# A change to a kernel

A Trainium2 kernel in Tile. Each change is traced through the code before it is run; then its result is given, and at the end why.

## The inputs

From the reference program:

~~~python
kernel_name = 'mk_macaron_d2_jaxref_r8_4ce686'
~~~

The reference program's inputs, by name, type and shape:

~~~text
L0_attn_x: float32 [16, 512, 128]
L0_attn_Wq_down: float32 [128, 1024]
L0_attn_Wk_down: float32 [128, 1024]
L0_attn_Wv_down: float32 [128, 1024]
L0_attn_Wq_up_c: float32 [64, 4]
L0_attn_Wq_up_e: float32 [64, 4]
L0_attn_Wk_up_c: float32 [64, 4]
L0_attn_Wk_up_e: float32 [64, 4]
L0_attn_Wv_up: float32 [64, 8]
L0_attn_Wc: float32 [128, 128]
L0_ffn_gamma_light: float32 [128]
L0_ffn_wq_light: float32 [128, 512]
L0_ffn_wkv_light: float32 [128, 1024]
L0_ffn_wo_light: float32 [512, 128]
L0_ffn_q_routing_token: float32 [128]
L0_ffn_kv_routing_token: float32 [128]
L0_ffn_gamma_heavy: float32 [128]
L0_ffn_wq_heavy: float32 [128, 512]
L0_ffn_wkv_heavy: float32 [1024, 128]
L0_ffn_wo_heavy: float32 [512, 128]
L1_attn_in_proj_weight: float32 [384, 128]
L1_attn_in_proj_bias: float32 [384]
L1_attn_logit_scale: float32 [16, 1, 1]
L1_attn_head_scale: float32 [16, 1, 1]
L1_attn_out_w: float32 [128, 128]
L1_attn_out_b: float32 [128]
L1_ffn_router_weight: float32 [64, 128]
L1_ffn_expert_bias: float32 [64]
L1_ffn_w1: float32 [64, 128, 64]
L1_ffn_w2: float32 [64, 64, 128]
L1_ffn_sw1: float32 [256, 128]
L1_ffn_sw2: float32 [128, 256]
~~~

## The kernel

This version passes the check below. Parts that the changes do not touch are left out, as marked.

~~~python
import math
from contextlib import ExitStack, contextmanager
import concourse.bass as bass
import concourse.tile as tile
from concourse.ap import dram_disjoint_views
from concourse import mybir
from concourse.masks import make_identity
from concourse._compat import with_exitstack
F32 = mybir.dt.float32
FR = mybir.dt.float32r
BF = mybir.dt.bfloat16
I32 = mybir.dt.int32
# ... lines 13 to 16 left out
AX = mybir.AxisListType
PSUM = bass.MemoryType.PSUM
DRAM = bass.MemoryType.DRAM
ET = mybir.EngineType
# ... lines 21 to 26 stand in the diff
T = 512
NW = T // P
D = 128
EPS = 1e-5
def spread(lists, shares=None):
    shares = shares or [1.0] * len(lists)
    todo = sorted(((k + 0.5) / len(l) * shares[i], i, k) for i, l in enumerate(lists) for k in range(len(l)))
    for _, i, k in todo:
        lists[i][k]()
class Kern:
    def __init__(self, tc, ctx, A, out, stop=6):
# ... lines 38 to 41 left out
        self.dram = ctx.enter_context(tc.tile_pool(name="dram", bufs=1, space=DRAM))
# ... lines 43 to 45 left out
    def ordered(self, *engines):
        traced = self.nc.cur_bb.bb.instructions
        last = traced[-1]
        yield
        traced = self.nc.cur_bb.bb.instructions
        start = next(k for k in reversed(range(len(traced))) if traced[k] is last) + 1
# ... lines 52 to 61 left out
    def psum(self, tag, bufs, shape=(P, 512), dt=F32):
        self.n += 1
        return self.ps.tile(list(shape), dt, tag=tag, name=f"{tag}_{self.n}", bufs=bufs)
    def t(self, pool, shape, dt, tag, bufs=None):
        self.n += 1
        return pool.tile(list(shape), dt, tag=tag, name=f"{tag}_{self.n}", bufs=bufs)
# ... lines 68 to 75 left out
    def setup(self):
        nc, tc, A = self.nc, self.tc, self.A
        c = self.const
        self.ident = c.tile([P, P], F32, name="ident")
        make_identity(nc, self.ident)
        nc.scalar.preload_act_table_set("natural_log_exp_and_others")
        self.x = []
        for b in range(NB):
# ... lines 84 to 86 left out
            self.x.append(xb)
    def stats(self, bs, rms, ws=range(NW)):
        nc = self.nc
        tiles = [(b, w) for b in bs for w in ws]
        n = len(tiles)
        st = self.t(self.sm, [P, n, 6], F32, f"st{n}", 2)
        mv = self.t(self.sm, [P, n, 2], F32, f"mv{n}")
        for i, (b, w) in enumerate(tiles):
# ... lines 95 to 97 left out
        v = self.t(self.sm, [P, k, n], F32, f"v{k}{n}")
        y = self.t(self.sm, [P, k, n], F32, f"y{k}{n}")
        z = self.t(self.sm, [P, k, n], F32, f"z{k}{n}")
        nc.vector.tensor_scalar(v[:, 0, :], mv[:, :, 1], EPS, None, op0=ALU.add)
        if rms:
            u = self.t(self.sm, [P, n], F32, f"u{n}")
            nc.vector.reciprocal(u, v[:, 0, :])
            nc.vector.tensor_mul(u, u, mv[:, :, 1])
            nc.vector.tensor_scalar(v[:, 1, :], u, 1e-24 / D, 2.0 ** 40, op0=ALU.max, op1=ALU.mult)
# ... lines 107 to 110 left out
        nc.vector.tensor_scalar(z, z, -0.5, 1.5, op0=ALU.mult, op1=ALU.add)
        nc.vector.tensor_mul(y, y, z)
        mean, rstd = mv[:, :, 0], y[:, 0, :]
        if not rms:
            return mean, rstd, None
        cs = self.t(self.sm, [P, n], F32, f"cs{n}")
        nc.vector.scalar_tensor_tensor(cs, rstd, 2.0 ** 20, y[:, 1, :], op0=ALU.mult, op1=ALU.mult)
        su = self.t(self.sm, [P, n], F32, f"su{n}")
        nc.vector.scalar_tensor_tensor(su, v[:, 1, :], 2.0 ** -20, y[:, 1, :], op0=ALU.mult, op1=ALU.mult)
        return mean, cs, su
    def ffn_weights(self):
        nc, tc, A, c = self.nc, self.tc, self.A, self.const
        self.W = {}
        with tc.tile_pool(name="wprep", bufs=2, reuse_waits="tile") as wp:
            for kind in ("light", "heavy"):
# ... lines 126 to 131 left out
                nc.vector.tensor_scalar(wq, wq, gam, 0.125, op0=ALU.mult, op1=ALU.mult)
# ... lines 133 to 137 left out
                for g in range(2):
                    pq = self.psum("s", 2, (64, 512))
# ... lines 140 to 151 left out
                else:
# ... lines 153 to 156 left out
                    for g in range(2):
                        pv = self.psum("s", 2)
# ... lines 159 to 167 left out
                for g in range(2):
                    pm = self.psum("s", 2)
# ... lines 170 to 208 left out
    def ffn_front(self, st, b):
        nc = self.nc
        L = {}
        def norm():
            mean, cs, su = self.stats([b], True)
            L["xh"] = xh = self.t(self.pool, [P, NW, D], F32, "pr", 4)
            for w in range(NW):
                nc.vector.tensor_scalar(xh[:, w, :], self.x[b][:, w, :], mean[:, w:w + 1], cs[:, w:w + 1], op0=ALU.subtract, op1=ALU.mult)
            nc.sync.dma_start(st["xd"][b * T:(b + 1) * T, :].rearrange("(w p) d -> p w d", p=P), xh)
            for r in range(2):
                nc.vector.tensor_copy(st["su"][:, r, b * NW:(b + 1) * NW], su)
        def turn():
            pt = self.psum("tr", 2)
            for w in range(NW):
                nc.tensor.transpose(pt[:, w * P:(w + 1) * P], L["xh"][:, w, :], self.ident)
            L["xT"] = self.t(self.pool, [P, T], F32, "pT", 3)
            nc.scalar.copy(L["xT"], pt)
# ... lines 226 to 233 left out
    def route(self, st):
# ... lines 235 to 237 left out
        bank = self.psum("sm", 1)
        steps = []
        def begin():
            nc.tensor.transpose(bank[:, 0:P], st["su"].rearrange("p r t -> p (r t)"), self.ident)
            R["s"] = self.t(p, [P, P], F32, "rt_s", 1)
            nc.vector.tensor_mul(R["s"], st["s"], bank[:, 0:P])
            R["mx"] = self.t(p, [P, 1], F32, "rt_mx", 1)
            nc.vector.tensor_reduce(R["mx"], R["s"], axis=AX.X, op=ALU.max)
        def begin2():
            pm = bank[0:1, P:2 * P]
# ... lines 248 to 277 left out
        def keys():
            key = self.t(p, [P, P], F32, "rt_key", 1)
# ... lines 280 to 315 left out
        steps = [begin, begin2, begin3]
# ... lines 317 to 321 left out
    def soft(self, U, nh, nk, tag):
# ... lines 323 to 326 left out
        sm = self.t(self.sm, [P, nh], F32, f"{tag}sm")
# ... lines 328 to 337 left out
    def turn(self, pr):
        nc = self.nc
        pt = self.psum("tr", 2)
        for i in range(4):
            nc.tensor.transpose(pt[:, i * P:(i + 1) * P], pr[:, i * P:(i + 1) * P], self.ident)
        pT = self.t(self.pool, [P, 512], F32, "pT", 3)
        nc.vector.tensor_copy(pT, pt)
        return pT
    def pf(self):
        return self.psum("pj", 2, (P, D))
    def light(self, st, b):
        nc = self.nc
        W = self.W["light"]
        L = {}
        def begin():
            xh = self.t(self.pool, [P, NW, D], F32, "xhat2", 2)
            nc.sync.dma_start(xh, st["xd"][b * T:(b + 1) * T, :].rearrange("(w p) d -> p w d", p=P))
            pt = self.psum("tr", 2)
            for w in range(NW):
                nc.tensor.transpose(pt[:, w * P:(w + 1) * P], xh[:, w, :], self.ident)
            L["xT"] = (self.t(self.pool, [P, T], FR, "xTh", 2), self.t(self.pool, [P, T], FR, "xTl", 2))
            self.split(L["xT"][0], L["xT"][1], pt)
            L["v"] = {}
        def proj_v(w):
            tw = slice(w * P, (w + 1) * P)
            pv = self.psum("pj", 2)
# ... lines 364 to 366 left out
        def proj_t(g, h):
            if h == 0:
                L["t", g] = (self.t(self.pool, [P, 4, T], FR, "th", 2), self.t(self.pool, [P, 4, T], FR, "tl", 2))
            pj = self.psum("pj", 2)
# ... lines 371 to 377 left out
        def unit(g, w):
# ... lines 379 to 385 left out
            def turn():
                U["pT"] = self.turn(U["p"])
            def av():
# ... lines 389 to 399 left out
            def out():
                if g == 0 or w % 2 == 0:
                    return
                for w1 in (w - 1, w):
                    pf = self.pf()
# ... lines 405 to 409 left out
    def heavy(self, st, b):
        nc = self.nc
        W = self.W["heavy"]
        L = {}
        def begin():
            loc, gix, sel = st["routed"]
            xg = self.t(self.pool, [P, 3, D], F32, "xg", 3)
            for i, col in enumerate((gix[:, 0, b:b + 1], gix[:, 0, 16 + b:17 + b], gix[:, 1, 16 + b:17 + b])):
                nc.gpsimd.indirect_dma_start(xg[:, i, :], None, st["xd"], bass.IndirectOffsetOnAxis(col, axis=0))
            L["xg"] = xg
            L["oh"] = self.t(self.pool, [P, T], F32, "xhat2", 2)
            nc.vector.tensor_scalar(L["oh"], self.iota, loc[:, b:b + 1], None, op0=ALU.is_equal)
# ... lines 422 to 431 left out
        def proj_v(j):
            pv = self.psum("pj", 2)
# ... lines 434 to 436 left out
        def proj_t(g):
            pj = self.psum("pj", 2)
# ... lines 439 to 449 left out
        def unit(g):
# ... lines 451 to 455 left out
            def turn():
                U["pT"] = self.turn(U["p"])
            def av():
                if g == 0:
                    L["po"] = self.psum("o", 1)
                for j in range(2):
                    for e in range(2):
                        h = 2 * g + e
                        nc.tensor.matmul(L["po"][64 * e:64 * e + 64, g * P:(g + 1) * P], L["v"][j][:, h * 64:(h + 1) * 64],
                                         U["pT"][:, (2 * e + j) * P:(2 * e + j + 1) * P], start=(j == 0), stop=(j == 1))
                if g == 3:
                    L["at"] = self.t(self.pool, [P, 512], F32, "at", 1)
                    nc.vector.tensor_copy(L["at"], L["po"])
            def out():
# ... lines 470 to 472 left out
                pf = self.pf()
# ... lines 474 to 478 left out
            def add():
# ... lines 480 to 488 left out
    def pipeline(self, parts):
# ... lines 490 to 493 left out
        steps = []
# ... lines 495 to 499 left out
    def ffn(self, tag, gated=False):
        nc, tc = self.nc, self.tc
        with tc.tile_pool(name=f"ffn{tag}", bufs=1, reuse_waits="tile") as self.pool, tc.tile_pool(name=f"ffns{tag}", bufs=3, reuse_waits="tile") as self.sm, self.banks(f"ffn{tag}"):
# ... lines 503 to 564 left out
    def attn(self):
# ... lines 566 to 568 left out
        with tc.tile_pool(name="attn", bufs=1, reuse_waits="tile") as p, tc.tile_pool(name="attns", bufs=3, reuse_waits="tile") as self.sm, self.banks("attn"):
# ... lines 570 to 586 left out
            S = {}
            def front(b):
                L = {}
                def norm():
                    mean, rstd, _ = self.stats([b], False)
                    L["xn"] = self.t(p, [P, NW, D], F32, "xn", 1)
                    for w in range(NW):
                        nc.vector.tensor_scalar(L["xn"][:, w, :], self.x[b][:, w, :], mean[:, w:w + 1], rstd[:, w:w + 1], op0=ALU.subtract, op1=ALU.mult)
                def turn():
                    pt = self.psum("pj", 2)
                    for w in range(NW):
                        nc.tensor.transpose(pt[:, w * P:(w + 1) * P], L["xn"][:, w, :], self.ident)
                    L["x"] = (self.t(p, [P, T], FR, "axh", 1), self.t(p, [P, T], FR, "axl", 1))
                    self.split(L["x"][0], L["x"][1], pt)
                    L["f"] = self.t(p, [P, 2, T], F32, "qk", 1)
                def project(i, m):
                    pa = self.psum("pj", 2)
                    self.mm3(pa, self.AW["qk"[i], m], L["x"])
                    f = L["f"][:, i, :]
                    if m == 0:
                        nc.vector.tensor_mul(f, pa, self.rope[:, 0, :])
                    else:
                        r = self.t(p, [P, T], F32, "rot", 1)
                        nc.vector.tensor_mul(r, pa, self.rope[:, 1, :])
                        nc.gpsimd.tensor_add(f, f, r)
                def project_v():
                    pv = self.psum("pj", 2)
                    for w in range(NW):
                        tw = slice(w * P, (w + 1) * P)
                        self.mm3(pv[:, tw], (L["x"][0][:, tw], L["x"][1][:, tw]), self.AW["v", 0])
                    L["vs"] = self.t(p, [P, NW, NH, 8], F32, "vs", 4)
                    nc.scalar.copy(L["vs"], pv.rearrange("p (w h d) -> p w h d", w=NW, d=8))
# ... lines 619 to 634 left out
            def load(b, hf):
                u = (2 * b + hf) % NS
                Q, K = qs[u], ks[u]
                hs = slice(HH * hf, HH * hf + HH)
                pq, pk = (S[b]["pd"][i].rearrange("i (d h) t -> (i d) h t", d=8)[:, hs, :].rearrange("r h t -> r (h t)") for i in range(2))
                q, k = Q.rearrange("p h t -> p (h t)"), K.rearrange("p h t -> p (h t)")
                nc.sync.dma_start(k[64:80], pk[8:16].unsqueeze(0).to_broadcast([2, 8, HH * T]))
                nc.sync.dma_start(q[64:96], pq[8:24].unsqueeze(0).to_broadcast([2, 16, HH * T]))
                nc.sync.dma_start(k[80:96], pk[0:8].unsqueeze(0).to_broadcast([2, 8, HH * T]))
                nc.sync.dma_start(q[96:112], pq[0:16])
                nc.sync.dma_start(k[96:112], pk[8:24])
            def load_v(b, hf):
                nc.gpsimd.tensor_copy(va[hf][:, :, :, 0:8], S[b]["vs"][:, :, HH * hf:HH * hf + HH, :])
            def maxima(b, hf):
# ... lines 649 to 651 left out
                steps = []
# ... lines 653 to 665 left out
                def last():
                    pm = self.psum("pj", 2, (32, P))
                    nc.tensor.transpose(pm, mx.rearrange("p h i -> p (h i)"), self.ident)
                    mh = self.t(p, [32, P], BF, "mh", 2)
                    ml = self.t(p, [32, P], BF, "ml", 2)
                    nc.vector.tensor_copy(mh, pm)
                    nc.vector.tensor_sub(ml, pm, mh)
                    for row, src in ((112, mh), (113, ml)):
                        nc.sync.dma_start(Q[row:row + 1].rearrange("o h (i q) -> o (h i) q", i=NW), src)
                return steps, last
            def values(b, hf):
# ... lines 677 to 690 left out
                def av(hg, j):
                    if j == 0:
                        o["po", hg] = self.psum("o", 1)
                    for e in range(4):
                        mm(o["po", hg][32 * e:32 * e + 32, j * P:T], V[:, j, 4 * hg + e, :], o[hg, j, e], start=(j == 0), stop=(j == NW - 1))
                def norm(hg):
                    o["yT", hg] = self.t(p, [P, T], F32, "yT", 2)
                    nc.scalar.copy(o["yT", hg], o["po", hg])
                def norm2(hg):
                    pq = self.psum("pj", 2)
                    for i in range(NW):
                        nc.tensor.transpose(pq[:, i * P:(i + 1) * P], o["yT", hg][:, i * P:(i + 1) * P], self.ident)
                    rc = self.t(p, [P, 16], F32, "rc", 2)
                    nc.vector.reciprocal(rc, pq.rearrange("p (g d) -> p g d", d=32)[:, :, 8])
# ... lines 705 to 707 left out
                    nc.vector.tensor_mul(S[b]["Y"][:, :, g0:g0 + 32].rearrange("p i (h d) -> p i h d", d=8),
                                         pq.rearrange("p (i h d) -> p i h d", i=NW, d=32)[:, :, :, 0:8],
                                         rc.rearrange("p (i h) -> p i h", i=NW).unsqueeze(3).to_broadcast([P, NW, 4, 8]))
                steps, late = [], []
                for hg in range(2):
                    for j in range(NW):
                        per = 4 // (NW - j) if j >= 2 else 1
                        steps += [lambda e0=e0, hg=hg, j=j, per=per: exps(hg, j, e0, per) for e0 in range(0, 4, per)]
                        late.append([lambda hg=hg, j=j: av(hg, j)] + ([lambda hg=hg: norm(hg)] if j == NW - 1 else []))
                        if len(late) > LAG:
                            steps += late.pop(0)
                return steps, sum(late, []) + [lambda: norm2(0)], [lambda: norm2(1)]
            def back(b):
                L = S[b]
                def turn():
                    pt = self.psum("pj", 2)
                    for i in range(NW):
                        nc.tensor.transpose(pt[:, i * P:(i + 1) * P], L["Y"][:, i, :], self.ident)
                    L["YT"] = self.t(p, [P, T], F32, "YT", 1)
                    nc.vector.tensor_copy(L["YT"], pt)
                def out():
                    pf = self.psum("pj", 2)
                    for i in range(NW):
                        mm(pf[:, i * P:(i + 1) * P], L["YT"][:, i * P:(i + 1) * P], self.wc, start=True, stop=True)
                    xv = self.x[b].rearrange("p w d -> p (w d)")
                    nc.vector.tensor_add(xv, xv, pf)
                return [turn, out]
            units = [(b, hf) for b in range(NB) for hf in range(2)]
            nu = len(units)
            with self.ordered(*ORD):
                for f in front(0):
                    f()
                for hf in range(2):
                    load(0, hf)
                load_v(0, 0)
                ms, last = maxima(0, 0)
                spread([ms + [last], front(1)])
                load(1, 0)
                ms, last = maxima(0, 1)
                spread([ms + [last], front(2)])
                tail, fr = [], []
                for k, (b, hf) in enumerate(units):
                    vs, l1, l2 = values(b, hf)
                    if k + 3 < nu:
                        load(*units[k + 3])
                    if k + 1 < nu:
                        tail.append(lambda: load_v(*units[k + 1]))
                    if hf == 0:
                        fr = front(b + 3) if b + 3 < NB else []
                    lists, shares = [vs, fr[5 * hf:5 * hf + 5], tail], [1.0, 1.0, 0.6]
                    if k + 2 < nu:
                        ms, last = maxima(*units[k + 2])
                        lists += [ms, [last]]
                        shares += [0.8, 1.8]
                    spread(lists, shares)
                    tail = l1 + l2 + (back(b) if hf == 1 else [])
                for f in tail:
                    f()
    def attn1_weights(self, p):
# ... lines 767 to 775 left out
        self.bo = p.tile([P, D], F32, name="bo")
        nc.sync.dma_start(self.bo, A["L1_attn_out_b"].rearrange("(o e) -> o e", o=1).to_broadcast([P, D]))
# ... lines 778 to 784 stand in the diff
        for k in range(2):
            nc.vector.tensor_copy(self.wiT[:, k * D:(k + 1) * D].rearrange("p (d h) -> p h d", d=8), pt[:, k, :].rearrange("p (h d) -> p h d", d=8))
            nc.vector.tensor_copy(self.bqk[:, k * D:(k + 1) * D].rearrange("p (d h) -> p h d", d=8), self.bi[:, k * D:(k + 1) * D].rearrange("p (h d) -> p h d", d=8))
        nc.vector.tensor_copy(self.wiT[:, 2 * D:], pt[:, 2, :])
        nc.vector.tensor_scalar(self.woT, pt[:, 3, :], hs, None, op0=ALU.mult)
# ... lines 790 to 794 left out
        nc.vector.tensor_scalar(self.qkf[:, 0, :], ls, 2.0 ** 20, None, op0=ALU.mult)
        nc.vector.memset(self.qkf[:, 1, :], 2.0 ** 20)
        self.identb1 = p.tile([P, P], BF, name="identb1")
        nc.vector.tensor_copy(self.identb1, self.ident)
    def attn1(self, gated=False):
        nc, tc = self.nc, self.tc
        mm = nc.tensor.matmul
        NS, CH, H = 3, 256, 16
        NC = NB * T // CH
        LEAD = 8
        with tc.tile_pool(name="attn1", bufs=1, reuse_waits="tile") as p, tc.tile_pool(name="attn1s", bufs=2, reuse_waits="tile") as self.sm, self.banks("attn1"):
            qh = [p.tile([P, H, 2, 2, 64], BF, name=f"qh{i}") for i in range(2)]
            kh = [p.tile([P, H, 2, 64], BF, name=f"kh{i}") for i in range(2)]
            kb = [p.tile([P, H, 2, 2, 64], BF, name=f"kb{i}") for i in range(NS)]
            qp = [p.tile([P, H, 2, 64], BF, name=f"qp{i}") for i in range(NS)]
            vb = [p.tile([P, 2, H, 32], F32, name=f"vb{i}") for i in range(NS)]
            tb = [p.tile([P, 4, 2, 2, 2, 64], BF, name=f"tb{i}") for i in range(2)]
            self.attn1_weights(p)
            cod = self.t(p, [P, 3, 2, 64], F32, "sq", 3)
# ... lines 814 to 830 left out
                nc.gpsimd.memset(vb[i][64:128, :, :, 24:25], 1.0)
            for i in range(2):
# ... lines 833 to 849 stand in the diff
            def front(c):
                L = {}
                steps = []
# ... lines 853 to 859 stand in the diff
                        f3 = L["f"].rearrange("p t k d h -> p (t k) d h")
# ... lines 861 to 875 stand in the diff
                    nc.vector.tensor_mul(y, y, z)
                    nc.vector.tensor_mul(y.rearrange("p (t e) -> p t e", t=2), y.rearrange("p (t e) -> p t e", t=2), self.qkf.rearrange("p k h -> p (k h)").unsqueeze(1).to_broadcast([P, 2, 32]))
                    nc.gpsimd.tensor_mul(f3, f3, y.rearrange("p (t h) -> p t h", t=4).unsqueeze(2).to_broadcast([P, 4, 8, H]))
                def parts(i):
                    f4 = L["f"].rearrange("p t k d h -> p t k (d h)")
                    L["p", i] = self.t(p, [P, 2, 2, P], BF, f"part1{i}", (3, 2)[i])
                    nc.scalar.copy(L["p", i], f4)
                    if i == 0:
                        nc.gpsimd.tensor_sub(f4, f4, L["p", 0])
                    else:
                        L["p", 2] = self.t(p, [P, 2, 2, P], BF, "part12", 2)
                        nc.gpsimd.tensor_sub(L["p", 2], f4, L["p", 1])
                def turn(i):
# ... lines 889 to 895 stand in the diff
                    blk = {0: 2, 1: 1, 2: 3}[i]
                    if i == 0:
# ... lines 898 to 903 left out
                def store():
                    pp = self.t(self.dram, [4, 2, 8, H, 2 * 64], BF, "pp", 6)
                    pb = self.t(self.dram, [4, 2, 8, H, 2 * 2 * 64], BF, "pb", 6)
# ... lines 907 to 914 stand in the diff
                nc.sync.dma_start(qh[u][r].rearrange("p h t g e -> p (h t g e)"), pb[0].rearrange("g d h e -> (g d) (h e)"))
                nc.sync.dma_start(kh[u][r].rearrange("p h t e -> p (h t e)"), pp[3].rearrange("g d h e -> (g d) (h e)"))
            def load(c):
# ... lines 918 to 921 left out
                pq = pp.rearrange("i g d h e -> (i g d) (h e)")
                pk = pb.rearrange("i g d h e -> (i g d) (h e)")
                nc.sync.dma_start(q[0:64], pq[16:48].unsqueeze(0).to_broadcast([2, 32, H * 128]))
                nc.sync.dma_start(q[64:96], pq[0:32])
                nc.sync.dma_start(k[0:32], pk[32:48].unsqueeze(0).to_broadcast([2, 16, H * 256]))
                nc.sync.dma_start(k[32:64], pk[16:32].unsqueeze(0).to_broadcast([2, 16, H * 256]))
# ... lines 928 to 934 stand in the diff
                    r = slice(64 * g, 64 * g + 64)
                    nc.vector.tensor_add(vb[u][r, :, :, 16 * g:16 * g + 8], pv[r].rearrange("p t (h d) -> p t h d", d=8),
                                         self.bi[r, 256:384].rearrange("p (h d) -> p h d", d=8).unsqueeze(1).to_broadcast([64, 2, H, 8]))
            def maxima(c):
                u, v, r = c % NS, c // 2 % 2, slice(64 * (c % 2), 64 * (c % 2) + 36)
                mx = self.t(p, [P, H, 2], F32, "mx1", 2)
                steps = []
                def step(h):
# ... lines 943 to 945 left out
                            mm(ps[:, e, t, :], qh[v][r, h + e, t].rearrange("p g e -> p (g e)"), kh[v][r, h + e, t, :], start=True, stop=True)
                    nc.vector.tensor_reduce(mx[:, h:h + 4, :], ps, axis=AX.X, op=ALU.max, negate=True)
# ... lines 948 to 961 stand in the diff
                o = {}
                steps = []
# ... lines 964 to 970 left out
                def av(q):
                    if q == 0:
                        o["po"] = self.psum("o", 1, (P, 4, 2, 64))
                    for t in range(2):
                        for e in range(4):
                            mm(o["po"][32 * e:32 * e + 32, q, t, :], vb[u][:, t, 4 * q + e, :], o[4 * q][:, e, t, :], start=True, stop=True)
                    if q == 3:
# ... lines 978 to 984 stand in the diff
                    rc = self.t(p, [P, H, 2], F32, "rc1", 2)
                    nc.vector.reciprocal(rc, p4[:, :, :, 8])
# ... lines 987 to 993 stand in the diff
                        YQ[w] = self.t(p, [P, NB, P], F32, "YQ", 1)
                    dst = YQ[w][:, :, 16 * s:16 * s + 16].rearrange("p b (t g n) -> p g t n b", t=2, g=2)
                    src = pt.rearrange("p g (t n b) -> p g t n b", t=2, b=NB)
                    for g in range(2):
                        nc.vector.tensor_copy(dst[:, g], src[:, g])
                for q in range(4):
                    steps.append(lambda q=q: exps(4 * q))
                    if q:
                        steps.append(lambda q=q: av(q - 1))
                steps.append(lambda: av(3))
                return steps, [norm, turn]
# ... lines 1005 to 1011 stand in the diff
                        xv = self.x[b0 + i][:, w, :]
                        nc.vector.tensor_add(xv, xv, pf[:, i, :])
                return [lambda b0=b0: step(b0) for b0 in range(0, NB, 4)]
# ... lines 1015 to 1021 stand in the diff
                for k in range(5):
                    i = c + LEAD - k
                    if 0 <= i < NC:
                        if k == 0:
                            F[i] = front(i)
                        lists.append(F[i][k])
# ... lines 1028 to 1059 stand in the diff
        E = 64
        self.rwT = c.tile([P, E], F32, name="rwT")
        self.sw1T = c.tile([P, 2, P], F32, name="sw1T")
        self.sw2T = c.tile([P, 2, D], F32, name="sw2T")
        self.ebias = c.tile([P, E], F32, name="ebias")
        self.grp = c.tile([P, 16], F32, name="grp")
        self.gbase = c.tile([E, 1024], I16, name="gbase")
        self.io8 = c.tile([E, 8], F32, name="io8")
# ... lines 1068 to 1071 left out
        self.g = dict(keys=[c.tile([E, 1024], F32, name="keys")], sel=[c.tile([P, NW, 66], F32, name=f"sel{i}") for i in range(2)])
        with self.tc.tile_pool(name="mprep", bufs=1, reuse_waits="tile") as wp:
            rw = wp.tile([E, D], F32, name="rw")
# ... lines 1075 to 1079 left out
            nc.sync.dma_start(self.ebias, A["L1_ffn_expert_bias"].rearrange("(o e) -> o e", o=1).to_broadcast([P, E]))
            pt = self.psum("pj", 2, (P, 4, P))
            nc.tensor.transpose(pt[:, 0, 0:E], rw, self.ident[:E, :E])
            for k in range(2):
                nc.tensor.transpose(pt[:, 1 + k, :], s1[:, k, :], self.ident)
            nc.vector.tensor_copy(self.rwT, pt[:, 0, 0:E])
            nc.vector.tensor_copy(self.sw1T, pt[:, 1:3, :])
            pt = self.psum("pj", 2, (P, 2, P))
            for k in range(2):
                nc.tensor.transpose(pt[:, k, :], s2[:, k * P:(k + 1) * P], self.ident)
# ... lines 1090 to 1094 left out
            nc.vector.tensor_reduce(self.grp, g3, axis=AX.X, op=ALU.add)
            gi = wp.tile([E, 1024], I32, name="gi")
# ... lines 1097 to 1101 left out
            ji = wp.tile([E, 8], I32, name="ji")
# ... lines 1103 to 1113 left out
            for m in range(2):
                rt = self.dram.tile([NB * T + 1, 256], F32, name=f"rows{m}")
                nc.sync.dma_start(rt[NB * T:NB * T + 1, :], er)
                self.rows.append(rt)
                self.xTd.append(self.dram.tile([NB, P, T], F32, name=f"xTd{m}"))
        for s in self.g["sel"]:
            nc.vector.memset(s[:, :, E:E + 2], -3e38)
    def moe_clear(self):
        z = self.t(self.pool, [P, 2 * D], F32, "zero", 1)
        self.nc.gpsimd.memset(z, 0.0)
        steps = []
        for pl in self.planes:
            v = pl.rearrange("(p i r) d -> p i (r d)", p=P, r=2)
# ... lines 1127 to 1133 stand in the diff
        tiles = [(b, w) for b in bs for w in ws]
        L = {}
# ... lines 1136 to 1138 left out
        def norm():
            mean, rstd, _ = self.stats(bs, False, ws)
            nm = self.t(self.sm, [P, 4], F32, "gnm")
            nc.vector.scalar_tensor_tensor(nm, mean, -1.0, rstd, op0=ALU.mult, op1=ALU.mult)
            L["xr"] = xr = self.t(g, [P, 4, 256], F32, "xr", 2)
# ... lines 1144 to 1150 stand in the diff
            nc.scalar.copy(L["xT"], pt.rearrange("p (i t) -> p i t", i=4))
            xd = self.xTd[m]
            if len(bs) == 1:
                nc.sync.dma_start(xd[bs[0]], L["xT"].rearrange("p i t -> p (i t)"))
# ... lines 1155 to 1161 stand in the diff
            nc.scalar.activation(sc, pl, AF.Exp, scale=-1.0)
            nc.vector.tensor_scalar(sc, sc, 1.0, None, op0=ALU.add)
            nc.vector.reciprocal(sc, sc)
            nc.gpsimd.tensor_add(sb[:, :, 0:E], sc, self.ebias.unsqueeze(1).to_broadcast([P, 4, E]))
        def choose():
            t8 = self.t(g, [P, 4, 8], F32, "t8", 2)
            rp = self.t(g, [P, 4, 66], F32, "rp", 2)
            for i in range(4):
                nc.vector.max(t8[:, i, :], sb[:, i, 0:E])
# ... lines 1171 to 1174 left out
            nc.vector.tensor_tensor(mk, rp[:, :, 0:E], sb[:, :, 0:E], op=ALU.not_equal)
            if len(bs) == 1:
                nc.sync.dma_start(self.rows[m][bs[0] * T:(bs[0] + 1) * T, :].rearrange("(w p) d -> p w d", p=P), L["xr"])
# ... lines 1178 to 1184 stand in the diff
            k, gb = (v[:, 0] if len(bs) == 1 else v[:, :, 0] for v in (k, gb))
            nc.vector.scalar_tensor_tensor(k, pg, 0.0, gb, op0=ALU.is_gt, op1=ALU.mult)
            nc.vector.tensor_add(k, k, pg)
        return [norm, turn, score, choose, key]
    def select(self, p, R):
        nc = self.nc
        E = 64
        keys = self.g["keys"][0]
        kk = self.t(p, [E, 48], F32, "kk", 1)
        tok = self.t(p, [E, 48], F32, "tok48", 1)
        cand = self.t(p, [E, 48, 8], F32, "cand", 1)
# ... lines 1196 to 1200 left out
        def spell():
            ki = self.t(p, [E, 48], I32, "ki", 1)
            nc.vector.tensor_scalar(kk, kk, 256.0, None, op0=ALU.mult)
            nc.vector.tensor_copy(ki, kk)
            nc.vector.tensor_scalar(ki, ki, 255, None, op0=ALU.bitwise_and)
            bits = self.t(p, [E, 48], F32, "bits", 1)
            nc.vector.tensor_copy(bits, ki)
            nc.vector.tensor_sub(bits, kk, bits)
            nc.vector.tensor_scalar(bits, bits, 1.0 / 32.0, None, op0=ALU.mult)
            bi = self.t(p, [E, 48, 8], I32, "bi", 1)
            for j in range(8):
                nc.vector.tensor_scalar(bi[:, :, j], ki, j, 1, op0=ALU.logical_shift_right, op1=ALU.bitwise_and)
            bf = self.t(p, [E, 48, 8], F32, "bf", 1)
            nc.gpsimd.tensor_sub(cand, bits.unsqueeze(2).to_broadcast([E, 48, 8]), self.io8.unsqueeze(1).to_broadcast([E, 48, 8]))
            nc.vector.tensor_copy(bf, bi)
            nc.vector.tensor_mul(cand, cand, bf)
        def place():
            px = self.psum("sm", 1, (48, E))
            nc.tensor.transpose(px, tok, self.ident[:E, :E])
            tT = self.t(p, [48, E], F32, "tT", 1)
            nc.vector.tensor_scalar(tT, px, -1.0, float(NB * T), op0=ALU.mult, op1=ALU.add)
            pf = self.psum("sm", 1, (P, 8, 3))
            for i, ks in enumerate(((0, 1, 2), (2, 3, 4, 5), (5, 6, 7))):
                for k in ks:
                    o = P - (48 * k - P * i)
                    nc.tensor.matmul(pf[:, :, i], self.shift[:, o:o + P], tT.rearrange("j (g k) -> j k g", k=8)[:, k, :], start=(k == ks[0]), stop=(k == ks[-1]))
            R["tf"] = self.t(p, [P, 24], F32, "tf", 1)
            nc.vector.tensor_copy(R["tf"], pf.rearrange("p g i -> p (g i)"))
# ... lines 1229 to 1232 left out
    def moe(self, m, gated):
        nc, tc = self.nc, self.tc
        E = 64
        mm = nc.tensor.matmul
        rows, planes = self.rows[m], self.planes[m]
        with tc.tile_pool(name=f"moe{m}", bufs=1, reuse_waits="tile") as p, tc.tile_pool(name=f"moes{m}", bufs=4, reuse_waits="tile") as self.sm, self.banks(f"moe{m}"):
            w1 = p.tile([P, E, 64], F32, name="w1")
# ... lines 1240 to 1247 left out
            with self.ordered(*ORD):
                if not gated:
                    gs = [self.gate(m, [b], range(NW)) for b in range(NB)]
                    for _, b, k in sorted((3 * b + k, b, k) for b in range(NB) for k in range(5)):
                        gs[b][k]()
# ... lines 1253 to 1257 left out
                V = [dram_disjoint_views(planes[:], 24) for _ in range(2)]
                U = {}
                done = []
                def gather(g):
                    for i in range(3 * g, 3 * g + 3):
                        nc.gpsimd.indirect_dma_start(G[:, i, :], None, rows, bass.IndirectOffsetOnAxis(R["tix"][:, i:i + 1], axis=0))
                def place(g):
                    s = slice(3 * g, 3 * g + 3)
                    t = lambda n, sh: self.t(p, [P, 3] + sh, F32, n, 2)
                    w = t("pw", [E])
# ... lines 1268 to 1270 left out
                    nc.vector.tensor_reduce(su, w, axis=AX.X, op=ALU.add)
                    nc.vector.tensor_scalar(su, su, 1e-20, None, op0=ALU.add)
                    nc.vector.reciprocal(su, su)
                    nc.vector.tensor_mul(w8, w[:, :, 8 * g:8 * g + 8], self.own)
                    nc.vector.tensor_reduce(pr, w8, axis=AX.X, op=ALU.add)
                    nc.vector.scalar_tensor_tensor(prs[:, s], pr, 0.5, su, op0=ALU.mult, op1=ALU.mult)
                    c8 = G[:, s, 192 + 8 * g:200 + 8 * g]
                    nc.vector.tensor_mul(c8, c8, self.upto)
                    nc.vector.tensor_reduce(rk, G[:, s, 192:200 + 8 * g], axis=AX.X, op=ALU.add)
                    nc.vector.scalar_tensor_tensor(rk, rk, float(NB * T), R["tf"][:, s], op0=ALU.mult, op1=ALU.add)
                    nc.vector.tensor_scalar(dst[0][:, s], rk, -float(NB * T), None, op0=ALU.add)
                    nc.vector.tensor_scalar(d2, rk, 4.0 * NB * T, None, op0=ALU.is_ge)
                    nc.vector.scalar_tensor_tensor(d2, rk, 40.0 * NB * T, d2, op0=ALU.is_lt, op1=ALU.mult)
                    nc.vector.scalar_tensor_tensor(rk, rk, -4.0 * NB * T, self.dummy[:, s], op0=ALU.add, op1=ALU.subtract)
                    nc.vector.tensor_mul(rk, rk, d2)
                    nc.vector.tensor_add(dst[1][:, s], rk, self.dummy[:, s])
                def turn(g):
                    pt = self.psum("tr", 2, (P, 384))
                    for i in range(3):
                        nc.tensor.transpose(pt[:, i * P:(i + 1) * P], G[:, 3 * g + i, 0:D], self.ident)
                    U[g] = self.t(p, [P, 384], F32, "xs", 2)
                    nc.vector.tensor_copy(U[g], pt)
# ... lines 1293 to 1316 left out
                def shared(b):
                    L = {}
                    def load():
                        L["x"] = self.t(p, [P, T], F32, "sxT", 3)
                        nc.sync.dma_start(L["x"], self.xTd[m][b])
# ... lines 1322 to 1366 left out
    def build(self):
# ... lines 1368 to 1372 left out
        with ExitStack() as right:
            def moe_setup():
                c = right.enter_context(tc.tile_pool(name="c1", bufs=1, reuse_waits="tile", side="right"))
                self.gp = right.enter_context(tc.tile_pool(name="gate", bufs=1, reuse_waits="tile", side="right"))
# ... lines 1377 to 1451 left out
~~~

## The check

Each version is built for the chip and then run in the instruction-level simulator with its race detector on. The run must end, and the outputs must be finite and agree with the reference within bounds. A version can fail by a data race, a semaphore race, a deadlock, NaN or inf, wrong values, a read of memory that it has not written, or a refusal by the build. The simulator fills memory that was never written with NaN and refuses most reads of bytes that still belong to an earlier tile. Tile gives a tile its slot at its first write; tiles of one tag take their slots in the order in which the code first writes them, while other ready work may be reordered; a deadlock over slots is found when the kernel is built.

## Change 1, to the kernel above

~~~diff
--- before.py
+++ after.py
@@ -21,6 +21,10 @@
 RT = 0.98
 TL = 2
 SHM = 0.8
+FP = (0.02, 0.14, 0.2, 0.5, 0.25, 0.6, 0.16, 0.42, 0.72)
+VP = (0.3, 0.18, 0.43, 0.68, 0.93, 0.05)
+EP = (0.0, 0.25, 0.3, 0.5, 0.55, 0.75, 0.8, 0.97)
+TP = (0.1, 0.52)
 ORD = (ET.Activation, ET.PE)
 P = 128
 NB = 16
@@ -778,7 +782,7 @@
         self.wiT = p.tile([P, 3 * D], F32, name="wiT")
         self.woT = p.tile([P, D], F32, name="woT")
         self.bqk = p.tile([P, 2 * D], F32, name="bqk")
-        pt = self.psum("pj", 2, (P, 4, P))
+        pt = self.psum("pj", 3, (P, 4, P))
         for k in range(3):
             nc.tensor.transpose(pt[:, k, :], wr[:, k, :], self.ident)
         nc.tensor.transpose(pt[:, 3, :], wo, self.ident)
@@ -833,17 +837,25 @@
                 nc.vector.memset(tb[i], 0.0)
             XT, YQ, S = {}, {}, {}
             def prelude(w):
-                mean, rstd, _ = self.stats(range(NB), False, [w])
-                XT[w] = self.t(p, [P, P, NB], F32, "xT1", 2)
-                for b0 in range(0, NB, 4):
-                    xn = self.t(p, [P, 4, D], F32, "sq", 3)
-                    pt = self.psum("pj", 2)
+                L = {}
+                def begin():
+                    L["mean"], L["rstd"], _ = self.stats(range(NB), False, [w])
+                    XT[w] = self.t(p, [P, P, NB], F32, "xT1", 2)
+                def norm(b0):
+                    L[b0] = xn = self.t(p, [P, 4, D], F32, "sq", 3)
                     for i in range(4):
                         b = b0 + i
-                        nc.vector.tensor_scalar(xn[:, i, :], self.x[b][:, w, :], mean[:, b:b + 1], rstd[:, b:b + 1], op0=ALU.subtract, op1=ALU.mult)
-                        nc.tensor.transpose(pt[:, i * P:(i + 1) * P], xn[:, i, :], self.ident)
+                        nc.vector.tensor_scalar(xn[:, i, :], self.x[b][:, w, :], L["mean"][:, b:b + 1], L["rstd"][:, b:b + 1], op0=ALU.subtract, op1=ALU.mult)
                         nc.gpsimd.tensor_add(self.x[b][:, w, :], self.x[b][:, w, :], self.bo)
+                def turn(b0):
+                    pt = self.psum("pj", 3)
+                    for i in range(4):
+                        nc.tensor.transpose(pt[:, i * P:(i + 1) * P], L[b0][:, i, :], self.ident)
                     nc.scalar.copy(XT[w][:, :, b0:b0 + 4].rearrange("p n b -> p b n"), pt.rearrange("p (b n) -> p b n", b=4))
+                steps = [begin]
+                for b0 in range(0, NB, 4):
+                    steps += [lambda b0=b0: norm(b0), lambda b0=b0: turn(b0)]
+                return steps
             def tokens(c):
                 w, s = divmod(c, 8)
                 return XT[w][:, 16 * s:16 * s + 16, :].rearrange("p n b -> p (n b)")
@@ -853,7 +865,7 @@
                 def project(t):
                     if t == 0:
                         L["f"] = self.t(p, [P, 2, 2, 8, H], F32, "f", 5)
-                    pq = self.psum("pj", 2, (P, 256))
+                    pq = self.psum("pj", 3, (P, 256))
                     mm(pq, tokens(c)[:, t * P:(t + 1) * P], self.wiT[:, 0:256], start=True, stop=True)
                     nc.vector.tensor_add(L["f"][:, t].rearrange("p k d h -> p (k d h)"), pq, self.bqk)
                     if t == 1:
@@ -861,15 +873,16 @@
                         L["sq"] = self.t(p, [P, 4, 8, H], F32, "sq", 3)
                         nc.gpsimd.tensor_mul(L["sq"], f3, f3)
                 def norms():
-                    f3 = L["f"].rearrange("p t k d h -> p (t k) d h")
-                    sq = L["sq"]
-                    v = self.t(p, [P, 64], F32, "nv", 2)
-                    y = self.t(p, [P, 64], F32, "ny", 2)
-                    z = self.t(p, [P, 64], F32, "nz", 2)
-                    nc.vector.tensor_reduce(v.rearrange("p (t h) -> p t h", t=4), sq.rearrange("p t d h -> p t h d"), axis=AX.X, op=ALU.add)
+                    v = L["v"] = self.t(p, [P, 64], F32, "nv", 2)
+                    y = L["y"] = self.t(p, [P, 64], F32, "ny", 2)
+                    nc.vector.tensor_reduce(v.rearrange("p (t h) -> p t h", t=4), L["sq"].rearrange("p t d h -> p t h d"), axis=AX.X, op=ALU.add)
                     nc.vector.tensor_scalar(v, v, 1e-24, 2.0 ** 40, op0=ALU.max, op1=ALU.mult)
                     nc.scalar.activation(y, v, AF.Ln)
                     nc.scalar.activation(y, y, AF.Exp, scale=-0.5)
+                def norms2():
+                    f3 = L["f"].rearrange("p t k d h -> p (t k) d h")
+                    v, y = L["v"], L["y"]
+                    z = self.t(p, [P, 64], F32, "nz", 2)
                     nc.vector.tensor_mul(z, y, y)
                     nc.vector.tensor_mul(z, z, v)
                     nc.vector.tensor_scalar(z, z, -0.5, 1.5, op0=ALU.mult, op1=ALU.add)
@@ -889,7 +902,7 @@
                     if i == 0:
                         L["tp"] = self.t(p, [P, 4, 2, 2, 64], BF, "tp", 2)
                     tp, t2 = L["tp"], tb[c % 2]
-                    pt = self.psum("pj", 2, (P, 2, 2, 2, 64), BF)
+                    pt = self.psum("pj", 3, (P, 2, 2, 2, 64), BF)
                     for k in range(2):
                         for t in range(2):
                             nc.tensor.transpose(pt[:, k, :, t, :], L["p", i][:, t, k, :], self.identb1)
@@ -907,8 +920,8 @@
                     nc.sync.dma_start(pp.rearrange("i g d h e -> (d h) (i g) e"), L["tp"].rearrange("p i g t e -> p (i g) (t e)"))
                     nc.sync.dma_start(pb.rearrange("i g d h e -> (d h) (i g) e"), tb[c % 2].rearrange("p i g t a e -> p (i g) (t a e)"))
                     S[c] = (pp, pb)
-                return [[lambda: project(0), lambda: project(1)], [norms], [lambda: parts(0)], [lambda: parts(1)],
-                        [lambda: turn(0), lambda: turn(1), lambda: turn(2), store]]
+                return [[(FP[0], lambda: project(0)), (FP[1], lambda: project(1))], [(FP[2], norms), (FP[3], norms2)], [(FP[4], lambda: parts(0))], [(FP[5], lambda: parts(1))],
+                        [(FP[6], lambda: turn(0)), (FP[7], lambda: turn(1)), (FP[8], lambda: turn(2)), (FP[8], store)]]
             def load_max(c):
                 u, r = c // 2 % 2, slice(64 * (c % 2), 64 * (c % 2) + 16)
                 pp, pb = S[c]
@@ -928,7 +941,7 @@
                 nc.sync.dma_start(k[64:96], pk[32:64])
             def project_v(c):
                 u = c % NS
-                pv = self.psum("pj", 2, (P, 2, P))
+                pv = self.psum("pj", 3, (P, 2, P))
                 for t in range(2):
                     mm(pv[:, t, :], tokens(c)[:, t * P:(t + 1) * P], self.wiT[:, 256:384], start=True, stop=True)
                 for g in range(2):
@@ -948,14 +961,13 @@
                 for h in range(0, H, 4):
                     steps.append(lambda h=h: step(h))
                 def last():
-                    pm = self.psum("sm", 1, (32, P))
+                    pm = self.psum("pj", 3, (32, P))
                     nc.tensor.transpose(pm, mx.rearrange("p h t -> p (h t)"), self.ident)
                     mh = self.t(p, [32, P], BF, "mh1", 2)
                     nc.vector.tensor_copy(mh, pm)
                     for g in range(2):
                         nc.sync.dma_start(qp[u][100 + g:101 + g].rearrange("o h t e -> o (h t) e"), mh[:, 64 * g:64 * g + 64])
-                steps.append(last)
-                return steps
+                return steps, last
             def values(c):
                 w, s = divmod(c, 8)
                 u = c % NS
@@ -978,7 +990,7 @@
                         o["yT"] = self.t(p, [P, 4, P], F32, "yT1", 1)
                         nc.scalar.copy(o["yT"], o["po"].rearrange("p q t e -> p q (t e)"))
                 def norm():
-                    pq = self.psum("pj", 2, (P, 4, P))
+                    pq = self.psum("pj", 3, (P, 4, P))
                     for q in range(4):
                         nc.tensor.transpose(pq[:, q, :], o["yT"][:, q, :], self.ident)
                     p4 = pq.rearrange("p q (e g x) -> p (q e) g x", e=4, g=2)
@@ -987,7 +999,7 @@
                     o["Y"] = self.t(p, [P, 2, D], F32, "Y1", 2)
                     nc.vector.tensor_mul(o["Y"].rearrange("p g (h d) -> p h g d", d=8), p4[:, :, :, 0:8], rc.unsqueeze(3).to_broadcast([P, H, 2, 8]))
                 def turn():
-                    pt = self.psum("pj", 2, (P, 2, P))
+                    pt = self.psum("pj", 3, (P, 2, P))
                     for g in range(2):
                         nc.tensor.transpose(pt[:, g, :], o["Y"][:, g, :], self.ident)
                     if s == 0:
@@ -1005,7 +1017,7 @@
             def back(w):
                 steps = []
                 def step(b0):
-                    pf = self.psum("pj", 2, (P, 4, D))
+                    pf = self.psum("pj", 3, (P, 4, D))
                     for i in range(4):
                         mm(pf[:, i, :], YQ[w][:, b0 + i, :], self.woT, start=True, stop=True)
                     for i in range(4):
@@ -1015,7 +1027,7 @@
             F = {}
             gates = []
             def choices(w):
-                gs = [self.gate(1, range(b0, b0 + 4), [w]) for b0 in range(0, NB, 4)]
+                gs = [self.gate(1, range(b0, b0 + 4), [w], ("pj", 3)) for b0 in range(0, NB, 4)]
                 return [gs[j][k] for _, j, k in sorted((3 * j + k, j, k) for j in range(4) for k in range(5))]
             def fronts(c):
                 lists = []
@@ -1028,32 +1040,37 @@
                 return lists
             with self.ordered(*ORD):
                 nc.scalar.preload_act_table_set("natural_log_exp_and_others")
-                prelude(0)
-                tail = []
+                for f in prelude(0):
+                    f()
+                tail, more = [], []
                 for c in range(-LEAD, NC):
-                    lists = fronts(c)
+                    todo = [x for l in fronts(c) for x in l] + tail
+                    tail = []
                     if 0 <= c + 3 < NC:
                         load_max(c + 3)
                     if 0 <= c + 2 < NC:
                         load(c + 2)
-                        lists.append([lambda: project_v(c + 2)] + maxima(c + 2))
-                    nx = []
+                        ms, last = maxima(c + 2)
+                        todo += [(VP[0], lambda: project_v(c + 2))] + list(zip(VP[1:5], ms))
+                        tail.append((VP[5], last))
                     if c >= 0:
-                        vs, nx = values(c)
-                        lists.append(vs)
-                    lists.append(tail)
-                    if c >= 0 and gates:
-                        lists.append(gates[:3])
-                        gates = gates[3:]
-                    spread(lists)
-                    tail = nx
-                    if gated and c >= 0 and c % 8 == 0 and c:
-                        gates = choices(c // 8 - 1)
-                    if c >= 0 and c % 8 == 7:
-                        tail = nx + back(c // 8)
-                    if c % 8 == 5 and 0 <= c + 11 < NC:
-                        prelude((c + 11) // 8)
-                for f in tail + (choices(NW - 1) if gated else []):
+                        vs, late = values(c)
+                        todo += zip(EP, vs)
+                        tail += zip(TP, late)
+                    if c % 8 == 6 and 0 <= c + 10 < NC:
+                        more += prelude((c + 10) // 8)
+                    if gated and c >= 9 and c % 8 == 1:
+                        more += choices(c // 8 - 1)
+                    if c >= 8 and c % 8 == 0:
+                        more += back(c // 8 - 1)
+                    n = 5 if c % 8 >= 6 else 4
+                    todo += [((k + 0.4) / n, f) for k, f in enumerate(more[:n])]
+                    more = more[n:]
+                    for _, f in sorted(todo, key=lambda x: x[0]):
+                        f()
+                for _, f in tail:
+                    f()
+                for f in back(NW - 1) + (choices(NW - 1) if gated else []):
                     f()
     def moe_weights(self, c):
         nc, A = self.nc, self.A
@@ -1127,7 +1144,7 @@
             for i in range(0, 108, 9):
                 steps.append(lambda v=v, i=i: self.nc.sync.dma_start(v[:, i:i + 9, :], z.unsqueeze(1).to_broadcast([P, 9, 2 * D])))
         return steps
-    def gate(self, m, bs, ws):
+    def gate(self, m, bs, ws, bank=("sm", 1)):
         nc, g = self.nc, self.gp
         E = 64
         mm = nc.tensor.matmul
@@ -1144,7 +1161,7 @@
             for i, (b, w) in enumerate(tiles):
                 nc.scalar.activation(xr[:, i, 0:D], self.x[b][:, w, :], AF.Identity, scale=rstd[:, i:i + 1], bias=nm[:, i:i + 1])
         def turn():
-            pt = self.psum("sm", 1)
+            pt = self.psum(*bank)
             for i in range(4):
                 nc.tensor.transpose(pt[:, i * P:(i + 1) * P], L["xr"][:, i, 0:D], self.ident)
             L["xT"] = self.t(g, [P, 4, P], F32, "gxT", 1)
@@ -1155,7 +1172,7 @@
             else:
                 nc.sync.dma_start(xd[bs[0]:bs[-1] + 1, :, ws[0] * P:(ws[0] + 1) * P].rearrange("b p t -> p b t"), L["xT"])
         def score():
-            pl = self.psum("sm", 1, (P, 4, E))
+            pl = self.psum(*bank, (P, 4, E))
             for i in range(4):
                 mm(pl[:, i, :], L["xT"][:, i, :], self.rwT, start=True, stop=True)
             sc = L["xr"][:, :, 128:192]
@@ -1178,7 +1195,7 @@
             else:
                 nc.sync.dma_start(self.rows[m][0:NB * T].rearrange("(b w p) d -> w p b d", p=P, w=NW)[ws[0], :, bs[0]:bs[-1] + 1, :], L["xr"])
         def key():
-            pg = self.psum("sm", 1, (E, 4, 16))
+            pg = self.psum(*bank, (E, 4, 16))
             for i in range(4):
                 mm(pg[:, i, :], L["xr"][:, i, 192:256], self.grp, start=True, stop=True)
             k, gb = (v.rearrange("e (b w g) -> e b w g", b=NB, w=NW)[:, bs[0]:bs[-1] + 1, ws[0]:ws[-1] + 1, :] for v in (keys, self.gbase))
~~~

### Trace

1. The hunks in order.
- Constants `FP`, `VP`, `EP`, `TP`: sort keys of length 9, 6, 8, 2.
- `attn1_weights`, `prelude`, `project`, `turn`, `project_v`, `values.norm`, `values.turn`, `back`: PSUM tag "pj" goes from 2 to 3 slots.
- `prelude`: split into `begin`, `norm(b0)`, `turn(b0)`, 9 steps; tags "sq" (3), "xT1" (2); writes `self.x`.
- `norms` split into `norms` and `norms2`; tags "nv", "ny", "nz" (2 each).
- `front` returns keyed steps.
- `maxima`: `last` moves from "sm" to "pj" and is returned apart; it writes `qp[u]` rows 100 and 101.
- `choices` and `gate`: a `bank` argument, ("pj", 3) inside `attn1`, default ("sm", 1).
- Main loop: `spread` replaced by a sort on keys, with a queue `more` for `prelude`, `back`, `choices`.

2. PSUM count. The Trainium skill, "PSUM — Partial Sum Buffer", gives 8 banks of 2 KiB per partition. "pj" gains one bank. The two printed users of "sm" in `attn1`, `last` and the three `gate` tiles, all move to "pj", so "sm" gives one back. The new tenants are (32, P) fp32 at 512 B, (P, 512) at 2048 B, (P, 4, 64) at 1024 B and (64, 4, 16) at 256 B; each fits a bank. The tags of `step(h)` and `exps` are left out. `self.psum(*bank, (P, 4, E))` unpacks to tag, bufs, shape, matching `def psum(self, tag, bufs, shape=..., dt=F32)`. Every printed "pj" tile is written and read inside one step, so three slots cannot form a cycle.

3. Lengths. NC = 16·512/256 = 32, and c runs from -8 to 31. `maxima` makes 4 steps (h = 0, 4, 8, 12) and `VP[1:5]` has 4 keys. `values` makes exps0, exps4, av0, exps8, av1, exps12, av2, av3, which is 8, against 8 rising keys in `EP`. `late` has 2 steps against `TP`. No `zip` drops a step. `turn(2)` and `store` share 0.72; the sort is stable and uses the key alone, so `store` stays second. `lambda: project_v(c + 2)` runs within the same trip, before c moves.

4. The queue `more`, gated case.
- c=6: `prelude(2)` adds 9, n=5 leaves 4; c=7 empties it.
- c=8: `back(0)` adds 4, n=4 empties it.
- c=9: `choices(0)` adds 20; c=9 to 13 take 4 each.
- c=14: `prelude(3)`, and so on. At c=22, 32 < 32 is false, so no prelude.
- c=24: `back(2)`; c=25 to 29: `choices(2)`. `back(3)` and `choices(3)` follow the loop.
- c=-2: in Python -2 % 8 is 6 and c+10 = 8, so `prelude(1)` runs at c=-2 and -1. At c=-8 the guard `c >= 8` blocks `back`.
Every window gets its prelude, back and gate once, and `more` is empty at the end.

5. Is `XT[w]` complete before its first read? Step k=0 of `fronts(c)` projects chunk c+8. Chunk 8 (w=1) is projected at c=0, after the prelude ends at c=-1; chunk 16 at c=8 after c=7; chunk 24 at c=16 after c=15. Slot reuse with 2 slots: `XT[2]` is first written by `turn(0)` at c=6, key 2.4/5 = 0.48, and takes the slot of `XT[0]`. Its last reader is `project_v(7)` at c=5. `XT[3]` at c=14 follows `project_v(15)` at c=13. Both releases precede the new write.

6. Tag "sq", 3 slots, now held across steps. `project(1)` at trip c writes a tile at 0.14, and `norms` reads it at trip c+1, key 0.2. With A the tile from c=5:
- c=6: B (0.14), A read (0.2), norm0 C (0.28), turn0 reads C (0.48), norm4 D (0.68) takes A's slot, turn4 (0.88).
- c=7, four steps with n=5: norm8 E (0.08) takes the slot of C or D, both read. Live are B and E. `project(1)` writes F at 0.14, giving B, E, F, exactly three. B is read at 0.2, E at 0.28, norm12 at 0.48 finds a free slot.
Should slots rotate strictly instead, E would land on B's slot while B's reader sits at 0.2, later on the same VectorE queue. Counting allocations A, B, C, D, E gives slots 0, 1, 2, 0, 1. Tile allocates from a free pool, and the slot of C is released at turn0 of c=6, so E has a slot. The old code issued four "sq" tiles in `prelude` while one from `project(1)` was outstanding, which strict rotation could not have built either. The count of three is tight but holds.

7. `last` moves one trip later. `maxima(c+2)` runs at trip c, `last` at trip c+1, key 0.05, and `values(c+2)` at trip c+2. Slot u = (c+2) % 3. `load` at trip c+1 writes slot (c+3) % 3 = c % 3, whose reader `values(c)` ended at trip c; the reader at trip c+1 uses (c+1) % 3. Slot (c+2) % 3 is untouched by both, and rows 100 and 101 are written a full trip ahead of their read. Last trip: `maxima(31)` at c=29, `last` at 30, `values(31)` at 31. "mx1" has 2 slots: the old tile is read at 0.05 and the next is first written at 0.18. u, mx and the DMA target are bound per call of `maxima`.

8. `late` steps. `norm` (0.1) of chunk c reads `o["yT"]` at trip c+1; "yT1" has one slot and its next write is av3 at 0.97. `po` is copied out at 0.97, before the next av0 at 0.3. `YQ[w]` has one slot. At c=8, `turn` of chunk 7 writes the last columns of `YQ[0]` at 0.52, yet `back(0)` is queued in the same trip with keys 0.4/4 = 0.1, 0.35, 0.6, 0.85. Does `step(0)` at 0.1 read `YQ[0]` before chunk 7 has written it?

9. Following that. `dst = YQ[w][:, :, 16 * s:16 * s + 16]` with s=7 covers columns 112 to 127 for all 16 b. `step(b0)` runs `mm(pf[:, i, :], YQ[w][:, b0 + i, :], self.woT, ...)`, reading all 128 columns. `values(7)` at c=7 puts its `turn` in `tail` with key 0.52, run at c=8. `if c >= 8 and c % 8 == 0: more += back(c // 8 - 1)` fires at c=8, and step 4 shows `more` empty beforehand, so k=0 and 1 get 0.1 and 0.35. Both come before 0.52. The old order was `tail = nx + back(c // 8)`, with `turn` first in one list. `YQ[0]` is the first tile of "YQ", written for s=0 to 6 only at that point, so columns 112 to 127 for b=0 to 7 were never written under that name. Tile sees a read followed by a write and keeps that order. The same happens at c=16 and 24. `back(3)` follows the final `tail` and is sound.

10. What do those bytes hold? Pools of `ffn` and `attn` were opened and closed before `attn1`, so the slot most likely still belongs to an earlier tile, and that read is refused. If the bytes are fresh, they are NaN. The addresses are not printed.

11. Remaining places. `norms2` (0.5) follows `norms` (0.2) in one trip, and `parts(0)` comes a trip later. `choices(0)` starts at c=9, after `back(0)`. `turn(0)` at 0.16 reads parts from earlier trips.

12. Weighing. Slots and banks close in steps 2, 5 and 6, with "sq" a tight count. The early read of `YQ[0][:, 0:4, 112:128]` at c=8 is fixed by the code order and occurs on every schedule. The forecast is a failure there as a read of unwritten or foreign bytes.

Verdict before the run: it reads memory that it has not written, or goes out of bounds (chance of passing: 3 in 100).

### Result

The version read memory that it had not written, or went out of bounds.

~~~text
RuntimeError: Attempt to read data for sbuf tensor YQ_8877_33933 (id: 5248) accessed memory that's potentially conflicting with
  - pT_5558_20848 (line 71, id: 3032)
  - lmx_7464_27667 (line 71, id: 4327)
  - lmx_7482_27733 (line 71, 
~~~

## Trying a fix

Step 9 found this. The message's `YQ_8877_33933` is the tile that `back(0)` reads before chunk 7's `turn`; `pT_5558_20848` and the `lmx` tiles are earlier tenants. The cut message ends there. Repair: run `back` after key 0.52, before the next trip's `turn` claims YQ's one slot.

~~~diff
--- before.py
+++ after.py
@@ -1063,5 +1063,5 @@
                         more += choices(c // 8 - 1)
                     if c >= 8 and c % 8 == 0:
-                        more += back(c // 8 - 1)
+                        todo += zip((0.6, 0.7, 0.8, 0.9), back(c // 8 - 1))
                     n = 5 if c % 8 >= 6 else 4
                     todo += [((k + 0.4) / n, f) for k, f in enumerate(more[:n])]
~~~

At c=8, 16 and 24 all four `back` steps now follow `turn` at 0.52 and end before the next window's first `YQ` write in the following trip. `choices` still starts a trip later, and `more` is empty at those trips. Each step needs one "pj" slot, read within that step. The counts for "sq" and "xT1" do not change. The remaining risk is a fault in left-out lines that the refused read hid. Chance of passing: 90 in 100.

The patched version passed the check.

The pass confirms that `back` after key 0.52 ends the early read; it was not run on a chip. The patch cures the fault and keeps the keyed sort, the deferred `turn` and the queue for `prelude` and `choices`. It gives up the even spread of `back` over the trip, which now falls in the last part. Lowering both `TP` keys below 0.1, in the same order, is another place in the code; it was not tried.

## Why change 1 failed

The rule comes from the code: the sorted key order is the traced order, and a read traced before its write is kept before it. In the passing kernel `tail = nx + back(c // 8)` held `turn` ahead of `back` in one list.

A chip would be harmed too (not run): stale bytes would feed 16 rows of `pf`, added into `self.x` for b = 0 to 7.

The trace in hindsight. Steps 8 and 9 decided it, and their keys hold on a recount. Step 6 is false in one argument: "which strict rotation could not have built either". The reader of the outstanding "sq" tile is the VectorE `tensor_reduce` in `norms`. It does not depend on `prelude`, `ORD` names only the Activation and PE engines, and ready work may be reordered, so being traced after `prelude` does not show that it would block; the build's success is what settles that three slots suffice. The message settles step 10: the bytes belonged to earlier tiles, not fresh NaN. Step 2 rested on left-out PSUM tags of `step(h)` and `exps`; the build found space. No second fault showed in the patched version.

To carry over. When steps of one ordered list are moved into a sort on keys, compute the key of each consumer and of the last deferred producer in the trip where they meet, especially at a window boundary such as `c % 8 == 0`.
